# A change to a kernel

A Trainium2 kernel in raw Bass. Each change is traced through the code before it is run; then its result is given, and at the end why.

## The inputs

The reference program's inputs, by name, type and shape:

~~~text
L0_attn_x: float32 [8, 512, 128]
L0_attn_fw_Win: float32 [128, 512]
L0_attn_fw_convw: float32 [256, 4]
L0_attn_fw_convb: float32 [256]
L0_attn_fw_Wx: float32 [256, 40]
L0_attn_fw_Wdt: float32 [8, 256]
L0_attn_fw_bdt: float32 [256]
L0_attn_fw_Alog: float32 [256, 16]
L0_attn_fw_D: float32 [256]
L0_attn_fw_Wout: float32 [256, 128]
L0_attn_bw_Win: float32 [128, 512]
L0_attn_bw_convw: float32 [256, 4]
L0_attn_bw_convb: float32 [256]
L0_attn_bw_Wx: float32 [256, 40]
L0_attn_bw_Wdt: float32 [8, 256]
L0_attn_bw_bdt: float32 [256]
L0_attn_bw_Alog: float32 [256, 16]
L0_attn_bw_D: float32 [256]
L0_attn_bw_Wout: float32 [256, 128]
L0_attn_fwn_w: float32 [128]
L0_attn_fwn_b: float32 [128]
L0_attn_fin_w: float32 [128]
L0_attn_fin_b: float32 [128]
L0_attn_ff_W1: float32 [128, 256]
L0_attn_ff_b1: float32 [256]
L0_attn_ff_W2: float32 [256, 128]
L0_attn_ff_b2: float32 [128]
L0_ffn_w1_w: float32 [512, 128]
L0_ffn_w1_s: float32 [512]
L0_ffn_w2_w: float32 [512, 128]
L0_ffn_w2_s: float32 [512]
L0_ffn_h1_w: float32 [512, 512]
L0_ffn_h1_s: float32 [512]
L0_ffn_h2_w: float32 [512, 512]
L0_ffn_h2_s: float32 [512]
L0_ffn_w3_w: float32 [128, 512]
L0_ffn_w3_s: float32 [128]
L1_attn_wq: float32 [128, 1024]
L1_attn_wk_down: float32 [128, 64]
L1_attn_wv_down: float32 [128, 64]
L1_attn_wk_up: float32 [32, 128]
L1_attn_wv_up: float32 [32, 128]
L1_attn_wo: float32 [1024, 128]
L1_ffn_w_gate: float32 [128, 8]
L1_ffn_w1: float32 [8, 128, 256]
L1_ffn_w3: float32 [8, 128, 256]
L1_ffn_w2: float32 [8, 256, 128]
~~~

## The kernel

This version passes the check below. Parts that the changes do not touch are left out, as marked.

~~~python
import itertools
from contextlib import ExitStack
import numpy as np
import concourse.bass as bass
from concourse import mybir
F32 = mybir.dt.float32
BF16 = mybir.dt.bfloat16
U32 = mybir.dt.uint32
ALU = mybir.AluOpType
ACT = mybir.ActivationFunctionType
AX = mybir.AxisListType
P = 128
T = 512
TT = T // P
D = 128
DI = 256
NH = DI // P
S = 16
R = 8
CU = P // S
NJ = 32 // CU
KC = 4
NU = NH * 16
HID = 512
NC = HID // P
HEADS, KV, LAT = 8, 2, 32
REP = HEADS // KV
E, EH = 8, 256
EPS = 1e-5
SMALL = 0.008
MASKED = -3.0e38
C_ID, C_CEN, C_MEAN, C_RED, C_MASK, C_LT, C_PICK, C_END = 0, 128, 256, 384, 512, 640, 704, 708
# ... lines 33 to 44 left out
    return c
PER = dict(
    x_in=16, kept=16 * 4, stored=16, **{f"ring{i}": 16 * 8 for i in range(8)},
    full_h=12, full_d=3, full=0, y_red=16, att=10,
    xT=1, xkeep=1, z=4, u=4, xd=2, cut=32, brep=32, crep=32, brow=2, absd=4, rpos=4, expd=4, third=4,
    logd=4, series=4, dt=4, du=4, bset=2,
    dA=64, dbu=64, scan=64, hc=64, yskip=4, gated=4, resid=2, sq=6, rstd=6, norm=6,
    s=1, relu=2, a1=4, h0=4, g1=4, g2=4,
    qT=2, kT=4, kz=1, vlat=1, smax=16, split=2, mT=1, pexp=10, rz=2, yT=2,
    x3=1, lg=1, gmax=1, gexp=1, gates=1, ea=16, eh=16, eo=8, acc=8, mv=1, trs=1, outn=1,
    logv=7, lnz=2, dve_m=12, dve_r=15,
)
UNITS = 2 * NU
RING = 8
REDUCE_LAG = 7
AHEAD = 3
WRAP_SCAN, WRAP_REDUCE, WRAP_GATE = 0, 2, 3
DT_SLOT = {1: (4, 5), 2: (22, 23), 3: (38, 39)}
GATE_SLOT = {21: 0, 37: 1, 53: 2}
TILES = ((0, 3), (1, 2))
MAXIMA = 2 * REP * 2
def maximum(i):
    return i // (2 * REP), i // 2 % REP, i % 2
def rounds():
    units = [[(t, j) for t in tiles for j in range(t + 1)] for tiles in TILES]
    return [(k, pair) for k in range(KV) for pair in zip(*units)]
ROUNDS = rounds()
LAST = len(ROUNDS) // KV
def expert_steps():
    for pair in range(0, E + 2, 2):
        yield from (("gate", e) for e in (pair, pair + 1) if e < E)
        yield from (("down", e - 2) for e in (pair, pair + 1) if e >= 2)
        yield from (("up", e) for e in (pair, pair + 1) if e < E)
HEAD = [["xT"], ["xi00", "xi01"], ["z00", "z01"], ["x0"], ["dtp0"], [], ["xi10", "xi11"], ["z10", "z11"], ["x1"]]
HEAD_INDEX = {name: i for i, name in enumerate(itertools.chain(*HEAD))}
HEAD_PIECES = {"zero": HEAD[:6], "one": HEAD[6:], "keep": [[]]}
def freed_head(name):
    half = 2 * int(name[-2]) + int(name[-1]) + 1 if name[0] in "xz" and len(name) > 2 else 0
    if name == "xT":
        return "xT", 1
    if name[:2] == "xi":
        return "u", half
    if name == "dtp0":
        return "rpos", 1
    return ("z", half) if name[0] == "z" else ("xd", int(name[1]) + 1)
def rest_uses():
    uses = [[("mo0", "norm", 1), ("mo1", "norm", 2)], [("var0", "rstd", 1), ("var1", "rstd", 2)],
            [("ff0", "relu", 1), ("ff1", "relu", 2)], [("mo2", "norm", 3)], [("var2", "rstd", 3)],
            [("mo3", "norm", 4)], [("var3", "rstd", 4)]]
    for c in range(0, NC, 2):
        uses += [[(f"a{c}", "a1", c + 1), (f"a{c + 1}", "a1", c + 2)], [(f"b{c}", "h0", c + 1), (f"b{c + 1}", "h0", c + 2)]]
    uses += [[(f"g1_{c}", "g1", c + 1)] for c in range(NC)]
    uses += [[(f"g2_{c}", "g2", c + 1)] for c in range(NC)]
    uses += [[("fo", "resid", 1)], [("var4", "rstd", 5)]]
    uses += [[("q0", "qT", 1), ("q1", "qT", 2)], [("k", "kT", 4), ("v", "vlat", 1)]]
    uses += [[(f"s{i}", "smax", i + 1)] for i in range(MAXIMA)] + [[("mT", "mT", 1)]]
    for i in range(len(ROUNDS) + 1):
        uses += [[(f"e{i}", "pexp", i + 1)] if i < len(ROUNDS) else []]
        if i % LAST == 1:
            uses[-1] += [(f"att{i // LAST}", "yT", i // LAST + 1)]
    uses += [[("ao", "resid", 2)], [("var5", "rstd", 6)]]
    uses += [[("x3", "x3", 1), ("lg", "lg", 1)]]
    for step, e in expert_steps():
        if step == "gate":
            uses += [[(f"ea{e}{c}", "ea", 2 * e + c + 1) for c in range(2)]]
        elif step == "up":
            uses += [[(f"eb{e}{c}", "eh", 2 * e + c + 1) for c in range(2)]]
        else:
            uses += [[(f"eo{e}", "eo", e + 1)]]
    return uses + [[], []]
REST = rest_uses()
REST_INDEX = {name: i for i, name in enumerate(name for step in REST for name, _, _ in step if name[:3] != "att")}
PER["full"] = len(REST_INDEX)
STEP = {name: k for k, step in enumerate(REST) for name, _, _ in step}
HOOKS = {0: ("one",), 1: ("one",), 2: ("one",), 6: ("keep",), STEP["fo"]: ("zero",), STEP["ao"]: ("zero",),
         STEP["var5"]: ("zero",), STEP["x3"]: ("zero",), STEP["x3"] + 1: ("zero",), STEP["x3"] + 2: ("zero",)}
FINAL_HOOKS = {k: names for k, names in HOOKS.items() if names != ("zero",)}
FIRST_HOOKS = {0: ("one",), 1: ("one",), 2: ("one",), 3: ("keep",), 17: ("zero",), 18: ("zero",), 19: ("zero",), 20: ("zero",),
               21: ("zero",), 22: ("zero",)}
EARLY = dict(mo0="g0", mo1="g1", xi10="g2", xi11="g3", var0="g2", var1="g3", z10="g2", z11="g3", ff0="g0", ff1="g1",
             x1="g2", mo2="g3", var2="g0", mo3="g1", var3="g2")
def section(hooks, zero, rest=True):
    pieces = {name: iter(HEAD_PIECES[name]) for name in HEAD_PIECES}
    turn = itertools.cycle(("g2", "g3"))
    uses = []
    for k, step in enumerate(REST if rest else [[]] * (max(hooks) + 1)):
        if rest and k in (STEP["a0"], STEP["ao"]):
            turn = itertools.cycle(("g3", "g0", "g1", "g2") if k == STEP["a0"] else ("g0", "g1", "g2", "g3"))
        names = [(name, semaphore, count, -1) for name, semaphore, count in step] if rest else []
        for hook in hooks.get(k, ()):
            names += [(name, *freed_head(name), zero if hook == "zero" else 0) for name in next(pieces[hook])]
        for name, *freed in names:
            if name[:3] == "att":
                banks = "g2", "g3"
            elif name[0] == "s":
                banks = ("g0", "g1") if int(name[1:]) % 2 == 0 else ("g2", "g3")
            elif name[0] == "e" and name[1:].isdigit():
                banks = "g0", "g1"
            elif name == "mT":
                banks = ("g0",)
            else:
                banks = (EARLY[name] if rest and name in EARLY else next(turn),)
            uses.append((name, banks, tuple(freed)))
    return uses
def place(uses, before):
    placed, last = {}, dict(before)
    for name, banks, freed in uses:
        waits = list(dict.fromkeys(last[bank] for bank in banks if last[bank]))
        placed[name] = banks, waits, REST_INDEX[name] if name in REST_INDEX else HEAD_INDEX.get(name)
        last.update({bank: freed for bank in banks})
    return placed, last
def later(last):
    return {bank: freed and (freed[0], freed[1] if freed[2] > -1 else PER[freed[0]], freed[2] - 1) for bank, freed in last.items()}
NONE = {f"g{i}": None for i in range(4)}
PROLOGUE, _after = place(section({k: ("zero",) for k in range(6)}, 0, False), NONE)
FIRST, _after = place(section(FIRST_HOOKS, 1, False), _after)
FIRST_LAST = [freed for freed in _after.values() if freed]
_, _after = place(section(HOOKS, 1), NONE)
BODY, _after = place(section(HOOKS, 1), later(_after))
FINAL, _after = place(section(FINAL_HOOKS, 1), later(_after))
FLUSH, _ = place(section({}, 1), later(_after))
WEIGHT = dict(mo0=5.3, var0=2.0, ff0=1.8, mo2=2.6, var2=1.0, mo3=1.8, var3=1.0, a0=2.0, b0=2.0, a2=2.0, b2=2.0, fo=3.6, var4=1.0,
              q0=3.1, k=1.6, mT=0.8, ao=1.8, var5=1.0, x3=1.5)
PIECE = dict(xT=0.9, xi00=7.2, z00=1.9, x0=1.7, dtp0=0.9, xi10=7.2, z10=1.9, x1=1.7)
def weight(k):
    name = REST[k][0][0] if REST[k] else "end"
    if name in WEIGHT:
        return WEIGHT[name]
    if name[:2] in ("g1", "g2"):
        return 3.6
    if name[0] == "s":
        return 1.6
    if name[0] == "e" and name[1:].isdigit():
        return 4.4
    return dict(ea=2.0, eb=2.0, eo=1.9, en=1.0)[name[:2]]
def follow():
    pieces = {name: iter(HEAD_PIECES[name]) for name in HEAD_PIECES}
    cost = [weight(k) + sum(PIECE[piece[0]] for hook in HOOKS.get(k, ()) for piece in [next(pieces[hook])] if piece)
            for k in range(len(REST))]
    steps, k, done = [0] * (WRAP_GATE), 0, 0.0
    each = sum(cost) / (UNITS - WRAP_GATE)
    for n in range(UNITS - WRAP_GATE):
        steps.append(0)
        while k < len(cost) and (done + cost[k] / 2 <= each * (n + 1) or n == UNITS - WRAP_GATE - 1):
            done += cost[k]
            k += 1
            steps[-1] += 1
    return steps
FOLLOW = follow()
TURN_EXTRA = 7
TURN_STEPS = [0] * 6 + [1, 0] * 23 + [0] * (UNITS - 52)
def idle():
    while True:
        yield
def side_by_side(units, rest, steps_of_slot, hooks, pieces):
    k = 0
    for steps in steps_of_slot:
        next(units)
        for _ in range(steps):
            next(rest)
            for name in hooks.get(k, ()):
                next(pieces[name])
            k += 1
def alone(steps):
    for _ in steps:
        pass
def two_layer_kernel(nc, a, out):
    B = a["x"].shape[0]
    with ExitStack() as ctx:
        def sb(name, shape, dt=F32):
            return ctx.enter_context(nc.sbuf_tensor("sb_" + name, shape, dt))
        def psum(name):
            return ctx.enter_context(nc.psum_tensor("ps_" + name, [P, T], F32))
        ps_pair = [ctx.enter_context(nc.psum_tensor(f"ps_pair{i}", [P, 2, T], F32)) for i in range(2)]
        bank = {name: psum(name) for name in ("in0", "in1", "brow", "y")}
        ps_in, ps_brow, ps_y = [bank["in0"], bank["in1"]], bank["brow"], bank["y"]
# ... lines 221 to 223 left out
        cut = nc.dram_tensor("cut_dram", [2, 2 * S, T], F32).ap()
        spread = nc.dram_tensor("spread_dram", [2 * NH, P, 2 * T], F32).ap()
# ... lines 226 to 235 left out
        one = sb("one", [P, 1])
# ... lines 237 to 240 left out
        cols = [sb(f"cols{d}", [P, 3, NH]) for d in range(2)]
        wx = [sb(f"wx{d}", [P, NH, R + 2 * S]) for d in range(2)]
        wdt = sb("wdt", [64 + R, DI])
        A = [sb(f"A{d}", [P, NU]) for d in range(2)]
# ... lines 245 to 271 left out
        xT = xpad[:, KC - 1:KC - 1 + T]
# ... lines 273 to 275 left out
        xd = sb("xd", [64 + R + 2 * S, T])
# ... lines 277 to 279 left out
        tlog = sb("tlog", [P, T])
# ... lines 281 to 307 left out
        x3 = yy[:].rearrange("p (n d) -> p n d", n=TT)
# ... lines 309 to 341 left out
        sem = {n: ctx.enter_context(nc.semaphore(n)) for n in PER}
        w_in = ctx.enter_context(nc.semaphore("w_in"))
        w_later = ctx.enter_context(nc.semaphore("w_later"))
        w_tp = ctx.enter_context(nc.semaphore("w_tp"))
        w_cp = ctx.enter_context(nc.semaphore("w_cp"))
        w_set = ctx.enter_context(nc.semaphore("w_set"))
        w_fold = ctx.enter_context(nc.semaphore("w_fold"))
        w_exp = ctx.enter_context(nc.semaphore("w_exp"))
        w_sum = ctx.enter_context(nc.semaphore("w_sum"))
        block = ctx.enter_context(nc.Block())
        turn_banks = [bank[f"g{i}"] for i in range(2)]
        def first(name):
            return 16 if name in ("x_in", "kept", "stored", "cut", "brep", "crep") or name.startswith("ring") else 1
        def counts(b, base=0):
            def at(ahead):
                def row(name, k):
                    if isinstance(b, int):
                        return max((b + base + ahead) * PER[name] + k + first(name), first(name))
                    more = (base + ahead) * PER[name] + k + first(name)
                    assert more > 0, (name, k, ahead)
                    return b * PER[name] + more
                return row
            return at
        def out_rows(b):
            return out[bass.ds(b, 1)].rearrange("o (n p) d -> p (o n) d", p=P)
        def turned():
            yield from (("alog", d) for d in range(2))
            yield from (("w1", 0), ("w2", 0))
            yield from (("h1", c) for c in range(NC))
            yield from (("h2", c) for c in range(NC))
            yield from (("bias", 0), ("w3", 0), ("wq", 0), ("wq", 1), ("wup", 0), ("wqk", 0), ("wvo", 0), ("wvo", 1))
        TURNED = list(turned())
        TURN = {x: i for i, x in enumerate(TURNED)}
        M_LOADS, R_LOADS = 19, 37
        @block.sync
        def _(sp):
# ... lines 378 to 421 left out
            def sequence(at, nxt, x_next=None):
                def count(row, name, k):
                    value = row(name, k)
                    if not isinstance(value, int):
                        sp.compute_val(value)
                    return value
                def keep(row, hf):
                    sp.wait_ge(sem["du"], row("du", hf + 1))
                    sp.dma_start(spread[hf], dd[:].rearrange("p a t -> p (a t)")).then_inc(sem["kept"], 16)
                def load(row, n):
                    hf, j, q = n // 16, n % 16 // 4, n % 4
                    kept, freed = count(row, "kept", 16 * (hf + 1)), count(row, "scan", n - RING + 1)
                    if n % 16 == 0:
                        sp.wait_ge(sem["kept"], kept)
                    sp.wait_ge(sem["scan"], freed)
                    rows = spread[hf, 32 * q + CU * j:32 * q + CU * (j + 1), :]
                    sp.dma_start(ring[:, n % RING, :, :].rearrange("p a t -> p (a t)"),
                                 rows.unsqueeze(0).broadcast_to([S, CU, 2 * T])
                                 ).then_inc(sem[f"ring{n % RING}"], 16)
                def keep_cut(row, d):
                    made, b_out, c_out = count(row, "xd", d + 1), count(row, "brep", 16 * d), count(row, "crep", 16 * d)
                    sp.wait_ge(sem["xd"], made)
                    sp.wait_ge(sem["brep"], b_out)
                    sp.wait_ge(sem["crep"], c_out)
                    sp.dma_start(cut[d], xd[64 * d + R:64 * d + R + 2 * S, :]).then_inc(sem["cut"], 16)
                def load_cut(row, d):
                    there, b_free, c_free = count(row, "cut", 16 * (d + 1)), count(row, "brow", d), count(row, "hc", NU * d - NU)
                    sp.wait_ge(sem["cut"], there)
                    sp.wait_ge(sem["brow"], b_free)
                    sp.dma_start(brep[:], cut[d, 0:S, :].unsqueeze(1).broadcast_to([S, CU, T])).then_inc(sem["brep"], 16)
                    sp.wait_ge(sem["hc"], c_free)
                    sp.dma_start(crep[d][:], cut[d, S:2 * S, :].unsqueeze(1).broadcast_to([S, CU, T])).then_inc(sem["crep"], 16)
                if x_next is None and nxt:
                    keep_cut(at(0), 0)
                    keep(at(0), 0)
                    load_cut(at(0), 0)
                    return
                for n in range(UNITS):
                    if n % 16 == 14 and n + 2 < UNITS:
                        keep(at(0), (n + 2) // 16)
                    load(at(0), n)
                    if n == 2 and nxt:
                        sp.wait_ge(sem["full_h"], at(0)("full_h", HEAD_INDEX["xT"] + 1))
                        sp.dma_start(xtok[:], x_next.rearrange("o (n p) d -> p (o n) d", p=P)).then_inc(sem["x_in"], 16)
                    elif n == 18:
                        keep_cut(at(0), 1)
                    elif n == 22:
                        load_cut(at(0), 1)
                if nxt:
                    keep_cut(at(1), 0)
                    keep(at(1), 0)
                    load_cut(at(1), 0)
            sequence(counts(0), True)
            sequence(counts(0), True, a["x"][1:2])
            with sp.Fori(0, B - 2) as b:
# ... lines 477 to 479 left out
        def _(pe):
# ... lines 481 to 528 left out
            pe.wait_ge(w_in, 16 * M_LOADS)
            def claim_of(at, tab):
                def claim(name):
                    for semaphore, count, ahead in tab[name][1]:
                        pe.wait_ge(sem[semaphore], at(ahead)(semaphore, count))
                    return bank[tab[name][0][0]]
                return claim
            def dt_product(row, hf):
                d, h = divmod(hf, NH)
                pe.wait_ge(sem["xd"], row("xd", d + 1))
                pe.wait_ge(sem["gated"], row("gated", hf - 1))
                rows = slice(64 * d, 64 * d + R)
                pe.matmul(ps_y[:], wdt[rows, h * P:(h + 1) * P], xd[rows, :], start=True, stop=True
                          ).then_inc(sem["full_d"], 1)
            def reduce(row, k):
                hf, j = divmod(k, 4)
                if j == 0 and hf < 3:
                    pe.wait_ge(sem["rpos"], row("rpos", hf + 2))
                elif j == 0:
                    pe.wait_ge(sem["gated"], row("gated", hf))
                pe.wait_ge(sem["hc"], row("hc", 4 * k + 4))
                for q in range(4):
                    red = const[:, C_RED + 32 * j:C_RED + 32 * j + 32]
                    ins = pe.matmul(ps_y[32 * q:32 * q + 32, :], red, hc[:, (4 * k + q) % 6, :],
                                    start=(j == 0), stop=(j == 3))
                ins.then_inc(sem["y_red"], 1)
            def units(at, prev, nxt):
                for n in range(UNITS):
                    if n == WRAP_REDUCE and prev:
                        reduce(at(-1), UNITS // 4 - 1)
                    for hf, slots in DT_SLOT.items():
                        if n == slots[0]:
                            dt_product(at(0), hf)
                    if n >= REDUCE_LAG and (n - REDUCE_LAG) % 4 == 0:
                        reduce(at(0), (n - REDUCE_LAG) // 4)
                    yield
            def head(at, ahead, d, tab):
                row, claim = at(ahead), claim_of(at, tab)
                def product(name, lhs, rhs, rows=slice(0, P)):
                    o = claim(name)
                    for i, (l, r) in enumerate(zip(lhs, rhs)):
                        ins = pe.matmul(o[rows, :], l, r, start=(i == 0), stop=(i == len(lhs) - 1))
                    ins.then_inc(sem["full_h"], 1)
                def shifted(k):
                    return xpad[:, k:k + T] if d == 0 else xpad[:, T + 2 * (KC - 1) - 1 - k:KC - 2 - k if k < KC - 1 else None:-1][:, 0:T]
                if d == 0:
                    pe.wait_ge(sem["x_in"], row("x_in", 16))
                    o = claim("xT")
                    for n in range(TT):
                        ins = pe.transpose(o[:, n * P:(n + 1) * P], xtok[:, n, :], ident)
                    ins.then_inc(sem["full_h"], 1)
                    yield
                pe.wait_ge(sem["xT"], row("xT", 1))
                for h in range(NH):
                    product(f"xi{d}{h}", [winx[d][:, k, h * P:(h + 1) * P] for k in range(KC)],
                            [shifted(k) for k in range(KC)])
                yield
                for h in range(NH):
                    product(f"z{d}{h}", [winz[d][:, h * P:(h + 1) * P]], [shifted(KC - 1)])
                yield
                pe.wait_ge(sem["u"], row("u", 2 * d + 2))
                product(f"x{d}", [wx[d][:, h, :] for h in range(NH)], [u[d][:, h, :] for h in range(NH)],
                        slice(64 * d, 64 * d + R + 2 * S))
                yield
                if d == 0:
                    pe.wait_ge(sem["xd"], row("xd", 1))
                    product("dtp0", [wdt[0:R, 0:P]], [xd[0:R, :]])
                    yield
                    yield
            def rest(at, tab):
                row, claim = at(-1), claim_of(at, tab)
                def done(ins):
                    ins.then_inc(sem["full"], 1)
                def product(name, lhs, rhs):
                    o = claim(name)
                    for i, (l, r) in enumerate(zip(lhs, rhs)):
                        ins = pe.matmul(o[:], l, r, start=(i == 0), stop=(i == len(lhs) - 1))
                    done(ins)
                pe.wait_ge(sem["xkeep"], row("xkeep", 1))
                pe.wait_ge(sem["gated"], row("gated", 4))
                for d in range(2):
                    product(f"mo{d}", [center] + [wout[d][:, h, :] for h in range(NH)],
                            [xkept[:]] + [gT[d][:, h, :] for h in range(NH)])
                yield
                def variance(n, squares):
                    pe.wait_ge(sem["sq"], row("sq", n + 1))
                    product(f"var{n}", [mean], [squares])
# ... lines 616 to 652 left out
                def group(k, hf):
                    return slice(LAT * (2 * k + hf), LAT * (2 * k + hf + 1))
# ... lines 655 to 700 left out
                def values(i):
                    k, units = ROUNDS[i]
                    if i % LAST == 0:
                        claim(f"att{k}")
                        pe.wait_ge(sem["vlat"], row("vlat", 1))
                    pe.wait_ge(sem["pexp"], row("pexp", i + 1))
                    for hf, (t, j) in enumerate(units):
                        for into, w in ((ps_att, vlat[:, j, k * LAT:(k + 1) * LAT]), (ps_z, ones[:])):
                            for r in range(REP):
                                ins = pe.matmul(into[LAT * r:LAT * (r + 1), t * P:(t + 1) * P], w,
                                                pexp[i % 3][:, hf, r * P:(r + 1) * P],
                                                start=(i % LAST == 0 and hf == 0), stop=(i % LAST == LAST - 1 and hf == 1))
                    ins.then_inc(sem["att"], 1)
# ... lines 714 to 746 left out
                def down(e):
                    o = claim(f"eo{e}")
                    pe.wait_ge(sem["eh"], row("eh", 2 * e + 2))
                    for n in range(TT):
                        for c in range(2):
                            ins = pe.matmul(o[:, n * D:(n + 1) * D], eh[:, e % 2, c, n * P:(n + 1) * P],
                                            ew2[:, e, c, :], start=(c == 0), stop=(c == 1))
                    done(ins)
# ... lines 755 to 784 left out
        def _(act):
            EXP_LN, SILU, GELU = "natural_log_exp_and_others", "silu_and_others", "gelu_and_others"
            loaded = [None]
            def table(name):
                if loaded[0] != name:
                    act.preload_act_table_set(name)
                    loaded[0] = name
# ... lines 792 to 798 left out
            def dt_step(row, hf, made):
                d, h = divmod(hf, NH)
                table(EXP_LN)
                act.wait_ge(sem["dt"], row("dt", hf))
                act.activation(tlog[:], made[:], ACT.Abs, bias=cols[d][:, 1, h:h + 1]
                               ).then_inc(sem["absd"], 1)
                act.wait_ge(sem["absd"], row("absd", hf + 1))
                act.activation(texp[:], tlog[:], ACT.Exp, scale=-1.0).then_inc(sem["expd"], 1)
                act.wait_ge(sem["expd"], row("expd", hf + 1))
                act.wait_ge(sem["kept"], row("kept", 16 * hf))
                act.activation(tser, texp[:], ACT.Identity, scale=1.0 / 3.0, bias=mhalf[:, 0:1]
                               ).then_inc(sem["third"], 1)
                act.activation(tlog[:], texp[:], ACT.Ln, bias=one[:, 0:1]).then_inc(sem["logd"], 1)
            def decay(row, n):
                table(EXP_LN)
                d, m = divmod(n, NU)
                half, j, q = m // 16, m % 16 // 4, m % 4
                g = (4 * half + q) * NJ + j
                act.wait_ge(sem[f"ring{n % RING}"], row(f"ring{n % RING}", 16 * (n // RING + 1)))
                act.activation(ring[:, n % RING, 0, :], ring[:, n % RING, 0, :], ACT.Exp,
                               scale=A[d][:, g:g + 1]).then_inc(sem["dA"], 1)
            def units(at, prev, nxt):
                for n in range(UNITS):
                    for hf, slots in DT_SLOT.items():
                        if n == slots[0]:
                            act.wait_ge(sem["full_d"], at(0)("full_d", hf))
                            dt_step(at(0), hf, ps_y)
                    for m in range(max(2 * n - 1, 0), 2 * n + 1) if n <= AHEAD else (n + AHEAD,):
                        if m < UNITS:
                            decay(at(0), m)
                    yield
            def head(at, ahead, d, tab, prev=True):
                row = at(ahead)
                def full(name):
                    act.wait_ge(sem["full_h"], row("full_h", tab[name][2] + 1))
                    return bank[tab[name][0][0]]
                if d == 0:
                    act.wait_ge(sem["full_h"], row("full_h", HEAD_INDEX["z11"] + 1 - PER["full_h"]))
                    act.activation(xT, full("xT")[:], ACT.Copy).then_inc(sem["xT"], 1)
                    yield
                table(SILU)
                if d == 0:
                    act.wait_ge(sem["gated"], row("gated", 2 - PER["gated"]))
                elif prev:
                    act.wait_ge(sem["full"], at(-1)("full", REST_INDEX["mo1"] + 1))
                for h in range(NH):
                    act.activation(u[d][:, h, :], full(f"xi{d}{h}")[:], ACT.Silu, bias=cols[d][:, 0, h:h + 1]
                                   ).then_inc(sem["u"], 1)
                yield
                table(SILU)
                act.wait_ge(sem["gated"], row("gated", 2 * d - 2))
                for h in range(NH):
                    act.activation(sz[d][:, h, :], full(f"z{d}{h}")[:], ACT.Silu).then_inc(sem["z"], 1)
                yield
                yield
                if d == 0:
                    dt_step(row, 0, full("dtp0"))
                    yield
                    yield
            def keep_x(at, prev):
                if prev:
                    act.wait_ge(sem["full"], at(-1)("full", REST_INDEX["mo3"] + 1))
                act.activation(xkept[:], xT, ACT.Copy).then_inc(sem["xkeep"], 1)
                yield
            def rest(at, tab, out_row):
                row = at(-1)
                def full(name):
                    act.wait_ge(sem["full"], row("full", tab[name][2] + 1))
                    return bank[tab[name][0][0]]
                def square(n, bias):
                    act.activation(sq[:], full(f"mo{n}")[:], ACT.Square, bias=bias).then_inc(sem["sq"], 1)
                def root(n):
                    table(EXP_LN)
                    act.wait_ge(sem["norm"], row("norm", n))
                    act.activation(rstd[:], full(f"var{n}")[:], ACT.Ln, bias=eps[:, 0:1]).then_inc(sem["logv"], 1)
                    table(EXP_LN)
                    act.wait_ge(sem["logv"], row("logv", n + 1))
                    act.activation(rstd[:], rstd[:], ACT.Exp, scale=-0.5).then_inc(sem["rstd"], 1)
# ... lines 877 to 936 left out
                        act.wait_ge(sem["full"], row("full", REST_INDEX[f"e{i}"] + 1))
                        if i >= 3:
                            act.wait_ge(sem["att"], row("att", i - 2))
# ... lines 940 to 943 left out
                        act.wait_ge(sem["att"], row("att", i))
# ... lines 945 to 954 left out
                act.activation(x3.rearrange("p n d -> p (n d)"), full("x3")[:], ACT.Copy).then_inc(sem["x3"], 1)
# ... lines 956 to 996 left out
        def _(dve):
# ... lines 998 to 1012 left out
                def link(ins):
                    links[0] += 1
                    ins.then_inc(w_fold, 1)
                    dve.wait_ge(w_fold, links[0])
# ... lines 1017 to 1058 left out
                    yield
                for _ in range(TURN_EXTRA):
                    yield
            def dt_step(row, hf, k, made=ps_y):
                d, h = divmod(hf, NH)
                def link(i, ins):
                    ins.then_inc(sem["dve_m"], 1)
                    dve.wait_ge(sem["dve_m"], row("dve_m", 3 * hf + i))
                if k == 0:
                    dve.wait_ge(sem["absd"], row("absd", hf + 1))
                    dve.tensor_scalar(tpos[:], made[:], cols[d][:, 1, h:h + 1], 0.0,
                                      ALU.add, ALU.max).then_inc(sem["rpos"], 1)
                elif k == 1:
                    dve.wait_ge(sem["series"], row("series", hf + 1))
                    link(1, dve.scalar_tensor_tensor(dd[:, 0, :], tser, 1.0, texp[:], ALU.add, ALU.mult))
                    dve.wait_ge(sem["logd"], row("logd", hf + 1))
                    link(2, dve.tensor_scalar(tsel, texp[:], SMALL, None, ALU.is_gt))
                    dve.memset(tick[:], 0.0)
                    link(3, dve.copy_predicated(dd[:, 0, :], tsel, tlog[:]))
                    dve.tensor_tensor(dd[:, 0, :], dd[:, 0, :], tpos[:], ALU.add).then_inc(sem["dt"], 1)
                    dve.wait_ge(sem["dt"], row("dt", hf + 1))
                    dve.tensor_tensor(dd[:, 1, :], dd[:, 0, :], u[d][:, h, :], ALU.mult
                                      ).then_inc(sem["du"], 1)
            def drive(row, n):
                if n % NU == 0:
                    dve.wait_ge(sem["brep"], row("brep", 16 * (n // NU + 1)))
                    dve.wait_ge(sem["dbu"], row("dbu", n))
                    dve.tensor_copy(ps_brow[:], brep[:]).then_inc(sem["brow"], 1)
                    dve.wait_ge(sem["brow"], row("brow", n // NU + 1))
                dve.wait_ge(sem["scan"], row("scan", n - 1))
                dve.wait_ge(sem[f"ring{n % RING}"], row(f"ring{n % RING}", 16 * (n // RING + 1)))
                dve.tensor_tensor(ps_in[n % 2][:], ring[:, n % RING, 1, :], ps_brow[:], ALU.mult
                                  ).then_inc(sem["dbu"], 1)
            def scan(row, n):
                dve.wait_ge(sem["dbu"], row("dbu", n + 1))
                dve.wait_ge(sem["dA"], row("dA", n + 1))
                dve.wait_ge(sem["hc"], row("hc", n - 3))
                dve.tensor_tensor_scan(hst[:, n % 4, :], ring[:, n % RING, 0, :], ps_in[n % 2][:], 0.0,
                                       ALU.mult, ALU.add).then_inc(sem["scan"], 1)
            def gate(at, ahead, hf, prev):
                row = at(ahead)
                d, h = divmod(hf, NH)
                dve.wait_ge(sem["y_red"], row("y_red", 4 * hf + 4))
                dve.scalar_tensor_tensor(ps_y[:], u[d][:, h, :], cols[d][:, 2, h:h + 1], ps_y[:],
                                         ALU.mult, ALU.add).then_inc(sem["yskip"], 1)
                dve.wait_ge(sem["yskip"], row("yskip", hf + 1))
                if d == 0 and prev:
                    dve.wait_ge(sem["full"], at(ahead - 1)("full", REST_INDEX["mo0"] + 1))
                o = gT[d][:, h, :] if d == 0 else gT[d][:, h, ::-1]
                dve.tensor_tensor(o, ps_y[:], sz[d][:, h, :], ALU.mult).then_inc(sem["gated"], 1)
            def units(at, prev, nxt):
                for n in range(UNITS):
                    for hf, slots in DT_SLOT.items():
                        if n in slots:
                            dt_step(at(0), hf, slots.index(n))
                    drive(at(0), n)
                    if n >= 1:
                        scan(at(0), n - 1)
                    elif prev:
                        scan(at(-1), UNITS - 1)
                    if n in GATE_SLOT:
                        gate(at, 0, GATE_SLOT[n], prev)
                    elif n == WRAP_GATE and prev:
                        gate(at, -1, 3, prev)
                    yield
            def head(at, ahead, d, tab):
                row = at(ahead)
                for _ in range(3 if d == 0 else 2):
                    yield
                rows = slice(64 * d, 64 * d + R + 2 * S)
                dve.wait_ge(sem["cut"], row("cut", 16 * d - 16))
                dve.wait_ge(sem["full_h"], row("full_h", tab[f"x{d}"][2] + 1))
                dve.tensor_copy(xd[rows, :], bank[tab[f"x{d}"][0][0]][rows, :]).then_inc(sem["xd"], 1)
                yield
                if d == 0:
                    for k in range(2):
                        dt_step(row, 0, k, bank[tab["dtp0"][0][0]])
                        yield
            def rest(at, tab):
                row = at(-1)
                def use(name):
                    return bank[tab[name][0][0]]
                def full(name):
                    dve.wait_ge(sem["full"], row("full", tab[name][2] + 1))
                    return use(name)
                links = [0]
                def link(ins):
                    links[0] += 1
                    ins.then_inc(sem["dve_r"], 1)
                    dve.wait_ge(sem["dve_r"], row("dve_r", links[0]))
                def scaled(n, dst):
                    dve.wait_ge(sem["rstd"], row("rstd", n + 1))
                    if n in (2, 3):
                        ins = dve.scalar_tensor_tensor(dst, use(f"mo{n}")[:], cb[:, n - 2:n - 1], rstd[:], ALU.add, ALU.mult)
                    else:
                        ins = dve.tensor_tensor(dst, use(f"mo{n}")[:] if n < 2 else res[:], (res if n == 1 else rstd)[:], ALU.mult)
                    return ins.then_inc(sem["norm"], 1)
# ... lines 1156 to 1178 left out
                dve.tensor_tensor(res[:], full("fo")[:], xn[:, 0, :], ALU.add).then_inc(sem["resid"], 1)
# ... lines 1180 to 1189 left out
                def split(tl):
                    m = nmax[:, tl, :, :, :].rearrange("p r k h -> p r (k h)")
                    hi, mid, lo = (nsplit[:, tl, :, :, part] for part in range(3))
                    dve.wait_ge(sem["smax"], row("smax", (tl + 1) * MAXIMA // 2))
                    link(dve.tensor_copy(hi, m))
                    link(dve.tensor_tensor(m, m, hi, ALU.subtract))
                    link(dve.tensor_copy(mid, m))
                    dve.tensor_tensor(lo, m, mid, ALU.subtract).then_inc(sem["split"], 1)
# ... lines 1198 to 1200 left out
                    dve.wait_ge(sem["full"], row("full", REST_INDEX[f"s{i}"] + 1))
# ... lines 1202 to 1214 left out
                dve.tensor_tensor(res[:], full("ao")[:], xn[:, 1, :], ALU.add).then_inc(sem["resid"], 1)
# ... lines 1216 to 1231 left out
                def more_gates():
                    link(dve.tensor_tensor(cgt, cgt, ceq, ALU.add))
                    link(dve.tensor_reduce(rank[:], cgt, AX.X, ALU.add))
                    dve.wait_ge(sem["gexp"], row("gexp", 1))
                    link(dve.scalar_tensor_tensor(gsel[:], rank[:], 2.0, lexp[:], ALU.is_lt, ALU.mult))
                    link(dve.tensor_reduce(gsum[:], gsel[:], AX.X, ALU.add))
                    link(dve.reciprocal(gsum[:], gsum[:]))
                    dve.tensor_tensor(gates[:], gsel[:], gsum[:].unsqueeze(2).broadcast_to([P, TT, E]), ALU.mult
                                      ).then_inc(sem["gates"], 1)
# ... lines 1241 to 1245 left out
                            dve.wait_ge(sem["full"], row("full", REST_INDEX[f"eo{e - 2}"] + 1))
# ... lines 1247 to 1294 left out
        def _(pool):
# ... lines 1296 to 1298 left out
            pool.memset(xpad[:], 0.0).then_inc(w_set, 1)
            def dt_step(row, hf):
                pool.wait_ge(sem["third"], row("third", hf + 1))
                pool.tensor_tensor(tser, tser, texp[:], ALU.mult).then_inc(sem["series"], 1)
            def read_out(row, n):
                if n % NU == 0:
                    pool.wait_ge(sem["crep"], row("crep", 16 * (n // NU + 1)))
                pool.wait_ge(sem["scan"], row("scan", n + 1))
                pool.wait_ge(sem["y_red"], row("y_red", (n - 6) // 4 + 1 if n >= 6 else 0))
                pool.tensor_tensor(hc[:, n % 6, :], hst[:, n % 4, :], crep[n // NU][:], ALU.mult
                                   ).then_inc(sem["hc"], 1)
            def head(at, ahead):
                for _ in range(4):
                    yield
                dt_step(at(ahead), 0)
                yield
                yield
            def units(at, prev, nxt):
                for n in range(UNITS):
                    for hf, slots in DT_SLOT.items():
                        if n == slots[0]:
                            dt_step(at(0), hf)
                    if n >= 1:
                        read_out(at(0), n - 1)
                    elif prev:
                        read_out(at(-1), UNITS - 1)
                    yield
            def rest(at):
                row = at(-1)
                for _ in range(21):
                    yield
                pool.wait_ge(sem["full"], row("full", REST_INDEX["fo"] + 1))
                pool.tensor_tensor(nought[:], nought[:], nought[:], ALU.mult)
                pool.memset(kz[:], 0.0).then_inc(sem["kz"], 1)
                for _ in range(2 + MAXIMA + 1 + len(ROUNDS) + 1):
                    yield
                for _ in range(3):
                    yield
                for step, e in expert_steps():
                    if step == "down":
                        if e == 0:
                            pool.wait_ge(sem["x3"], row("x3", 1))
                        else:
                            pool.wait_ge(sem["acc"], row("acc", e))
                        pool.wait_ge(sem["eo"], row("eo", e + 1))
                        pool.tensor_tensor(acc, gy[:, e % 2, :, :], x3 if e == 0 else acc, ALU.add
                                           ).then_inc(sem["acc"], 1)
                    yield
                yield
                yield
            at = counts(0)
            alone(head(at, 0))
            side_by_side(units(at, False, True), idle(), TURN_STEPS, FIRST_HOOKS, dict(one=idle(), zero=head(at, 1), keep=idle()))
            with pool.Fori(0, B - 2) as b:
                at = counts(b, 1)
                side_by_side(units(at, True, True), rest(at), FOLLOW, HOOKS, dict(one=idle(), zero=head(at, 1), keep=idle()))
            at = counts(B - 1)
            side_by_side(units(at, True, False), rest(at), FOLLOW, {}, {})
            at = counts(B)
            read_out(at(-1), UNITS - 1)
            alone(rest(at))
_PRE = {"L0_attn_": "", "L0_ffn_": "", "L1_attn_": "", "L1_ffn_": ""}
def _short(name):
    for pre in _PRE:
        if name.startswith(pre):
            short = name[len(pre):]
            return "e" + short if pre == "L1_ffn_" and short in ("w1", "w2", "w3") else short
    return name
def kernel(**inputs):
# ... lines 1368 to 1373 left out
    for name, value in list(inputs.items()) + [("const", constants())]:
# ... lines 1375 to 1377 left out
        args[_short(name)] = nc.dram_tensor(key, v.shape, _mybir.dt.from_np(v.dtype), kind="ExternalInput").ap()
    shape = inputs["L0_attn_x"].shape
    out = nc.dram_tensor("out_dram", shape, F32, kind="ExternalOutput").ap()
# ... lines 1381 to 1384 left out
~~~

## The check

Each version is built for the chip and then run in the instruction-level simulator with its race detector on. The run must end, and the outputs must be finite and agree with the reference within bounds. A version can fail by a data race, a semaphore race, a deadlock, NaN or inf, wrong values, a read of memory that it has not written, or a refusal by the build. The simulator fills memory that was never written with NaN and refuses most reads of bytes that still belong to an earlier tile.

## Change 1, to the kernel above

~~~diff
--- before.py
+++ after.py
@@ -45,7 +45,7 @@
     return c
 PER = dict(
     x_in=16, kept=16 * 4, stored=16, **{f"ring{i}": 16 * 8 for i in range(8)},
-    full_h=12, full_d=3, full=0, y_red=16, att=10,
+    full_h=15, full=0, y_red=16, att=10,
     xT=1, xkeep=1, z=4, u=4, xd=2, cut=32, brep=32, crep=32, brow=2, absd=4, rpos=4, expd=4, third=4,
     logd=4, series=4, dt=4, du=4, bset=2,
     dA=64, dbu=64, scan=64, hc=64, yskip=4, gated=4, resid=2, sq=6, rstd=6, norm=6,
@@ -58,8 +58,8 @@
 RING = 8
 REDUCE_LAG = 7
 AHEAD = 3
+KEEP_AT = {16: 2, 24: 3}
 WRAP_SCAN, WRAP_REDUCE, WRAP_GATE = 0, 2, 3
-DT_SLOT = {1: (4, 5), 2: (22, 23), 3: (38, 39)}
 GATE_SLOT = {21: 0, 37: 1, 53: 2}
 TILES = ((0, 3), (1, 2))
 MAXIMA = 2 * REP * 2
@@ -75,17 +75,18 @@
         yield from (("gate", e) for e in (pair, pair + 1) if e < E)
         yield from (("down", e - 2) for e in (pair, pair + 1) if e >= 2)
         yield from (("up", e) for e in (pair, pair + 1) if e < E)
-HEAD = [["xT"], ["xi00", "xi01"], ["z00", "z01"], ["x0"], ["dtp0"], [], ["xi10", "xi11"], ["z10", "z11"], ["x1"]]
+HEAD = [["xT"], ["xi00", "xi01"], ["z00", "z01"], ["x0"], ["dtp0"], [], ["dtp1"], [],
+        ["xi10", "xi11"], ["z10", "z11"], ["x1"], ["dtp2"], [], ["dtp3"], []]
 HEAD_INDEX = {name: i for i, name in enumerate(itertools.chain(*HEAD))}
-HEAD_PIECES = {"zero": HEAD[:6], "one": HEAD[6:], "keep": [[]]}
+HEAD_PIECES = {"zero": HEAD[:8], "one": HEAD[8:], "keep": [[]]}
 def freed_head(name):
     half = 2 * int(name[-2]) + int(name[-1]) + 1 if name[0] in "xz" and len(name) > 2 else 0
     if name == "xT":
         return "xT", 1
     if name[:2] == "xi":
         return "u", half
-    if name == "dtp0":
-        return "rpos", 1
+    if name[:3] == "dtp":
+        return "rpos", int(name[3]) + 1
     return ("z", half) if name[0] == "z" else ("xd", int(name[1]) + 1)
 def rest_uses():
     uses = [[("mo0", "norm", 1), ("mo1", "norm", 2)], [("var0", "rstd", 1), ("var1", "rstd", 2)],
@@ -116,11 +117,11 @@
 REST_INDEX = {name: i for i, name in enumerate(name for step in REST for name, _, _ in step if name[:3] != "att")}
 PER["full"] = len(REST_INDEX)
 STEP = {name: k for k, step in enumerate(REST) for name, _, _ in step}
-HOOKS = {0: ("one",), 1: ("one",), 2: ("one",), 6: ("keep",), STEP["fo"]: ("zero",), STEP["ao"]: ("zero",),
-         STEP["var5"]: ("zero",), STEP["x3"]: ("zero",), STEP["x3"] + 1: ("zero",), STEP["x3"] + 2: ("zero",)}
+HOOKS = {0: ("one",), 1: ("one",), 2: ("one",), STEP["a0"]: ("one",), STEP["b0"]: ("one",), STEP["g1_1"]: ("one",),
+         STEP["g1_2"]: ("one",), 6: ("keep",), STEP["fo"]: ("zero",), STEP["ao"]: ("zero",),
+         STEP["var5"]: ("zero",), STEP["x3"]: ("zero",), **{STEP["x3"] + i: ("zero",) for i in (1, 2, 14, 15)}}
 FINAL_HOOKS = {k: names for k, names in HOOKS.items() if names != ("zero",)}
-FIRST_HOOKS = {0: ("one",), 1: ("one",), 2: ("one",), 3: ("keep",), 17: ("zero",), 18: ("zero",), 19: ("zero",), 20: ("zero",),
-               21: ("zero",), 22: ("zero",)}
+FIRST_HOOKS = {**{k: ("one",) for k in (0, 1, 2, 4, 5, 7, 8)}, 3: ("keep",), **{k: ("zero",) for k in range(17, 25)}}
 EARLY = dict(mo0="g0", mo1="g1", xi10="g2", xi11="g3", var0="g2", var1="g3", z10="g2", z11="g3", ff0="g0", ff1="g1",
              x1="g2", mo2="g3", var2="g0", mo3="g1", var3="g2")
 def section(hooks, zero, rest=True):
@@ -156,7 +157,7 @@
 def later(last):
     return {bank: freed and (freed[0], freed[1] if freed[2] > -1 else PER[freed[0]], freed[2] - 1) for bank, freed in last.items()}
 NONE = {f"g{i}": None for i in range(4)}
-PROLOGUE, _after = place(section({k: ("zero",) for k in range(6)}, 0, False), NONE)
+PROLOGUE, _after = place(section({k: ("zero",) for k in range(8)}, 0, False), NONE)
 FIRST, _after = place(section(FIRST_HOOKS, 1, False), _after)
 FIRST_LAST = [freed for freed in _after.values() if freed]
 _, _after = place(section(HOOKS, 1), NONE)
@@ -165,7 +166,7 @@
 FLUSH, _ = place(section({}, 1), later(_after))
 WEIGHT = dict(mo0=5.3, var0=2.0, ff0=1.8, mo2=2.6, var2=1.0, mo3=1.8, var3=1.0, a0=2.0, b0=2.0, a2=2.0, b2=2.0, fo=3.6, var4=1.0,
               q0=3.1, k=1.6, mT=0.8, ao=1.8, var5=1.0, x3=1.5)
-PIECE = dict(xT=0.9, xi00=7.2, z00=1.9, x0=1.7, dtp0=0.9, xi10=7.2, z10=1.9, x1=1.7)
+PIECE = dict(xT=0.9, xi00=7.2, z00=1.9, x0=1.7, dtp0=0.9, dtp1=0.9, dtp2=0.9, dtp3=0.9, xi10=7.2, z10=1.9, x1=1.7)
 def weight(k):
     name = REST[k][0][0] if REST[k] else "end"
     if name in WEIGHT:
@@ -191,8 +192,8 @@
             steps[-1] += 1
     return steps
 FOLLOW = follow()
-TURN_EXTRA = 7
-TURN_STEPS = [0] * 6 + [1, 0] * 23 + [0] * (UNITS - 52)
+TURN_EXTRA = 9
+TURN_STEPS = [0] * 5 + [1] * 9 + [0] + [1, 0] * 14 + [0] * 16 + [1, 0, 1, 0]
 def idle():
     while True:
         yield
@@ -455,10 +456,15 @@
                     keep_cut(at(0), 0)
                     keep(at(0), 0)
                     load_cut(at(0), 0)
+                    keep(at(0), 1)
                     return
                 for n in range(UNITS):
-                    if n % 16 == 14 and n + 2 < UNITS:
-                        keep(at(0), (n + 2) // 16)
+                    if n in KEEP_AT:
+                        keep(at(0), KEEP_AT[n])
+                    if n == 60 and nxt:
+                        keep_cut(at(1), 0)
+                        keep(at(1), 0)
+                        load_cut(at(1), 0)
                     load(at(0), n)
                     if n == 2 and nxt:
                         sp.wait_ge(sem["full_h"], at(0)("full_h", HEAD_INDEX["xT"] + 1))
@@ -468,9 +474,7 @@
                     elif n == 22:
                         load_cut(at(0), 1)
                 if nxt:
-                    keep_cut(at(1), 0)
-                    keep(at(1), 0)
-                    load_cut(at(1), 0)
+                    keep(at(1), 1)
             sequence(counts(0), True)
             sequence(counts(0), True, a["x"][1:2])
             with sp.Fori(0, B - 2) as b:
@@ -533,18 +537,9 @@
                         pe.wait_ge(sem[semaphore], at(ahead)(semaphore, count))
                     return bank[tab[name][0][0]]
                 return claim
-            def dt_product(row, hf):
-                d, h = divmod(hf, NH)
-                pe.wait_ge(sem["xd"], row("xd", d + 1))
-                pe.wait_ge(sem["gated"], row("gated", hf - 1))
-                rows = slice(64 * d, 64 * d + R)
-                pe.matmul(ps_y[:], wdt[rows, h * P:(h + 1) * P], xd[rows, :], start=True, stop=True
-                          ).then_inc(sem["full_d"], 1)
             def reduce(row, k):
                 hf, j = divmod(k, 4)
-                if j == 0 and hf < 3:
-                    pe.wait_ge(sem["rpos"], row("rpos", hf + 2))
-                elif j == 0:
+                if j == 0:
                     pe.wait_ge(sem["gated"], row("gated", hf))
                 pe.wait_ge(sem["hc"], row("hc", 4 * k + 4))
                 for q in range(4):
@@ -556,9 +551,6 @@
                 for n in range(UNITS):
                     if n == WRAP_REDUCE and prev:
                         reduce(at(-1), UNITS // 4 - 1)
-                    for hf, slots in DT_SLOT.items():
-                        if n == slots[0]:
-                            dt_product(at(0), hf)
                     if n >= REDUCE_LAG and (n - REDUCE_LAG) % 4 == 0:
                         reduce(at(0), (n - REDUCE_LAG) // 4)
                     yield
@@ -590,9 +582,10 @@
                 product(f"x{d}", [wx[d][:, h, :] for h in range(NH)], [u[d][:, h, :] for h in range(NH)],
                         slice(64 * d, 64 * d + R + 2 * S))
                 yield
-                if d == 0:
-                    pe.wait_ge(sem["xd"], row("xd", 1))
-                    product("dtp0", [wdt[0:R, 0:P]], [xd[0:R, :]])
+                rows = slice(64 * d, 64 * d + R)
+                for h in range(NH):
+                    pe.wait_ge(sem["xd"], row("xd", d + 1))
+                    product(f"dtp{NH * d + h}", [wdt[rows, h * P:(h + 1) * P]], [xd[rows, :]])
                     yield
                     yield
             def rest(at, tab):
@@ -800,7 +793,7 @@
                 d, h = divmod(hf, NH)
                 table(EXP_LN)
                 act.wait_ge(sem["dt"], row("dt", hf))
-                act.activation(tlog[:], made[:], ACT.Abs, bias=cols[d][:, 1, h:h + 1]
+                act.activation(tlog[:], made()[:], ACT.Abs, bias=cols[d][:, 1, h:h + 1]
                                ).then_inc(sem["absd"], 1)
                 act.wait_ge(sem["absd"], row("absd", hf + 1))
                 act.activation(texp[:], tlog[:], ACT.Exp, scale=-1.0).then_inc(sem["expd"], 1)
@@ -819,10 +812,6 @@
                                scale=A[d][:, g:g + 1]).then_inc(sem["dA"], 1)
             def units(at, prev, nxt):
                 for n in range(UNITS):
-                    for hf, slots in DT_SLOT.items():
-                        if n == slots[0]:
-                            act.wait_ge(sem["full_d"], at(0)("full_d", hf))
-                            dt_step(at(0), hf, ps_y)
                     for m in range(max(2 * n - 1, 0), 2 * n + 1) if n <= AHEAD else (n + AHEAD,):
                         if m < UNITS:
                             decay(at(0), m)
@@ -851,8 +840,8 @@
                     act.activation(sz[d][:, h, :], full(f"z{d}{h}")[:], ACT.Silu).then_inc(sem["z"], 1)
                 yield
                 yield
-                if d == 0:
-                    dt_step(row, 0, full("dtp0"))
+                for hf in range(NH * d, NH * d + NH):
+                    dt_step(row, hf, lambda: full(f"dtp{hf}"))
                     yield
                     yield
             def keep_x(at, prev):
@@ -1059,7 +1048,7 @@
                     yield
                 for _ in range(TURN_EXTRA):
                     yield
-            def dt_step(row, hf, k, made=ps_y):
+            def dt_step(row, hf, k, made):
                 d, h = divmod(hf, NH)
                 def link(i, ins):
                     ins.then_inc(sem["dve_m"], 1)
@@ -1108,9 +1097,6 @@
                 dve.tensor_tensor(o, ps_y[:], sz[d][:, h, :], ALU.mult).then_inc(sem["gated"], 1)
             def units(at, prev, nxt):
                 for n in range(UNITS):
-                    for hf, slots in DT_SLOT.items():
-                        if n in slots:
-                            dt_step(at(0), hf, slots.index(n))
                     drive(at(0), n)
                     if n >= 1:
                         scan(at(0), n - 1)
@@ -1130,9 +1116,9 @@
                 dve.wait_ge(sem["full_h"], row("full_h", tab[f"x{d}"][2] + 1))
                 dve.tensor_copy(xd[rows, :], bank[tab[f"x{d}"][0][0]][rows, :]).then_inc(sem["xd"], 1)
                 yield
-                if d == 0:
+                for hf in range(NH * d, NH * d + NH):
                     for k in range(2):
-                        dt_step(row, 0, k, bank[tab["dtp0"][0][0]])
+                        dt_step(row, hf, k, bank[tab[f"dtp{hf}"][0][0]])
                         yield
             def rest(at, tab):
                 row = at(-1)
@@ -1307,17 +1293,15 @@
                 pool.wait_ge(sem["y_red"], row("y_red", (n - 6) // 4 + 1 if n >= 6 else 0))
                 pool.tensor_tensor(hc[:, n % 6, :], hst[:, n % 4, :], crep[n // NU][:], ALU.mult
                                    ).then_inc(sem["hc"], 1)
-            def head(at, ahead):
-                for _ in range(4):
-                    yield
-                dt_step(at(ahead), 0)
-                yield
-                yield
+            def head(at, ahead, d):
+                for _ in range(4 if d == 0 else 3):
+                    yield
+                for hf in range(NH * d, NH * d + NH):
+                    dt_step(at(ahead), hf)
+                    yield
+                    yield
             def units(at, prev, nxt):
                 for n in range(UNITS):
-                    for hf, slots in DT_SLOT.items():
-                        if n == slots[0]:
-                            dt_step(at(0), hf)
                     if n >= 1:
                         read_out(at(0), n - 1)
                     elif prev:
@@ -1347,13 +1331,13 @@
                 yield
                 yield
             at = counts(0)
-            alone(head(at, 0))
-            side_by_side(units(at, False, True), idle(), TURN_STEPS, FIRST_HOOKS, dict(one=idle(), zero=head(at, 1), keep=idle()))
+            alone(head(at, 0, 0))
+            side_by_side(units(at, False, True), idle(), TURN_STEPS, FIRST_HOOKS, dict(one=head(at, 0, 1), zero=head(at, 1, 0), keep=idle()))
             with pool.Fori(0, B - 2) as b:
                 at = counts(b, 1)
-                side_by_side(units(at, True, True), rest(at), FOLLOW, HOOKS, dict(one=idle(), zero=head(at, 1), keep=idle()))
+                side_by_side(units(at, True, True), rest(at), FOLLOW, HOOKS, dict(one=head(at, 0, 1), zero=head(at, 1, 0), keep=idle()))
             at = counts(B - 1)
-            side_by_side(units(at, True, False), rest(at), FOLLOW, {}, {})
+            side_by_side(units(at, True, False), rest(at), FOLLOW, FINAL_HOOKS, dict(one=head(at, 0, 1), keep=idle()))
             at = counts(B)
             read_out(at(-1), UNITS - 1)
             alone(rest(at))
~~~

### Trace

1. The diff, in order.
- `PER`: `full_h` goes from 12 to 15 and `full_d` is removed.
- `KEEP_AT` is added and `DT_SLOT` removed.
- `HEAD` gains dtp1, dtp2, dtp3 and empty pieces, and is split 8 and 7. `freed_head` frees a dtp bank by `rpos`.
- `HOOKS` and `FIRST_HOOKS` get four more "one" and two more "zero" entries. The prologue has 8 pieces.
- `PIECE` is extended, `TURN_EXTRA` goes from 7 to 9, and `TURN_STEPS` is rewritten.
- SP: `keep(1)` moves to the prologue or the end of a batch, keeps 2 and 3 to n = 16 and 24, and the next batch's cut work to n = 60.
- PE: `dt_product` is removed, and `reduce` at j = 0 always waits on `gated`, never on `rpos`. The dt products use the g banks.
- ACT, DVE, Pool: `dt_step` moves from `units` to `head`. Pool's `head` takes `d`.

2. Counts of the head. The names are xT, xi00, xi01, z00, z01, x0, dtp0, dtp1 (8) and xi10, xi11, z10, z11, x1, dtp2, dtp3 (7), total 15, matching `full_h=15`. "zero" has 8 pieces: xT, xi, z, x0, dtp0, [], dtp1, []. PE's `head` for d=0 yields 1+1+1+1+2+2 = 8, Pool's 4+4 = 8, DVE's 3+1+4 = 8. For d=1, Pool gives 3+4 = 7, DVE 2+1+4 = 7, and PE 3+4 = 7. `FIRST_HOOKS` has "one" at 0, 1, 2, 4, 5, 7, 8 (7) and "zero" at 17..24 (8). These agree.

3. `made()`: does the lambda see a late `hf`? `dt_step(row, hf, lambda: full(f"dtp{hf}"))` calls it before returning, while `hf` is still current. Closed.

4. Can keep 1 and keep 2 confuse the wait at load 16? `keep(at(0), 2)` waits `du` for 3 steps. Step 2 needs ACT past `row("kept", 16 * hf)` = 32 plus the first 16, so keep 1 has landed before keep 2 is issued. The full DMA count is waited for, which is what the Trainium skill demands for landed data. No foreign increment can fill it.

5. `spread[0]` is rewritten at n = 60. Load 59 waited for scan 52, which follows the ring waits of loads 0..15, so those reads are over. `spread[1]` is rewritten after load 63, likewise. `spread[2]` and `spread[3]` at n = 16 and 24 were last read in the previous batch, whose loads the scans had consumed.

6. `ps_y` without the rpos wait: the dt products have left `ps_y`, so only `reduce` and `gate` use it. `reduce` with j = 0 waits `gated` for hf, which is the last reader. The removed `gated hf-1` wait belonged to a write that is gone. A dtp bank is released by `rpos`; DVE reads it after `absd`, so ACT's read is also over.

7. Does SP stall at n = 16 in the first batch? With `TURN_STEPS`, slots 5..13 run k = 0..8. dtp2 is at k=4 (slot 9) and its second DVE half at slot 10; dtp3 is at k=7 and 8 (slots 12, 13). Slot 13 needs few loads, and load 15 needs 8 scans, done at slot 8. Keep 2 can be issued, then step 3 can run. No cycle.

8. Length of `TURN_STEPS`. `NH` = 256/128 = 2, `NU` = 32, `UNITS` = 64. Old: 6 + 46 + (64 - 52) = 64. New: `[0] * 5 + [1] * 9 + [0] + [1, 0] * 14 + [0] * 16 + [1, 0, 1, 0]` gives 5 + 9 + 1 + 28 + 16 + 4 = 63. The ones number 9 + 14 + 2 = 25, so k = 0..24 all happen and the hooks are complete. But is slot 63 reached?

9. `side_by_side` does `for steps in steps_of_slot: next(units)`. The first `next` runs n = 0 to its yield, and the 63rd runs n = 62. The body for n = 63 is never traced, and nothing drains the generator afterwards. Pool's printed call is `side_by_side(units(at, False, True), idle(), TURN_STEPS, FIRST_HOOKS, ...)`. In that batch Pool therefore emits `read_out` for 0..61 only; `read_out(at(0), 62)` sat in slot 63.

10. Pool then enters the loop with base 1. At n = 0, `read_out(at(-1), 63)` is its 63rd increment of `hc`, so hc reaches 63 above its first value at most. It waits for `scan` 64 completed. If DVE's first-batch call, in lines left out, uses the same list, DVE has skipped `drive(63)` and `scan(62)`. Its loop starts with `drive(at(0), 0)`, which waits `row("dbu", 0)` = 64 + 1 = 65. Only 63 increments plus the first 1 exist, that is 64, and DVE itself is the only incrementer. It waits for ever, and Pool with it.

11. If DVE nevertheless ran all 64 slots, does Pool still stop? At n = 1 of the loop it does `read_out(at(0), 0)`, waiting `row("y_red", 0)` = 16 + 1 = 17, all 16 reductions. Reduction 15 waits `row("hc", 64)` = 65, but hc stands at 64 and only Pool raises it. Pool waits on PE and PE on Pool. A hang follows from the printed Pool lines alone. If PE uses the same list it also loses `reduce(14)`, since (63 - 7) % 4 = 0, which leaves y_red one short again.

12. Does something fail earlier? Up to slot 62 of the first batch all waits match steps 4 to 7. Skipping slot 63 removes accesses and adds none. SP's loads 0..63 need scan 56 at most, so SP gets past. No unordered access or unwritten read shows before the stall. At the build, the generators simply end short, and no printed assertion compares the list with `UNITS`.

13. Weighing: the rearranged keeps, banks and dt steps hold up. The 63-entry list is one slot short, which leaves `hc` (and `dbu`, `scan`, `y_red` where the same list is used) one below what the second batch waits for, on every schedule. The expected first failure is a deadlock at the start of the loop's first trip.

Verdict before the run: it deadlocks (chance of passing: 3 in 100).

### Result

The version deadlocked.

~~~text
DeadlockException: Deadlock detected!
simulate(): machine quiescent with 24 timeline(s) still parked — deadlock:
  Core 0: DVE waits for an instruction of its own.
  The program has branches, so an instruction said to be still to come may never run.
  Core 0: DVE is stuck at I-5514 (TensorCopy, kernel.py:1075): dbu (Sem134) is 64 and must be >= 65. DVE I-5528 (TensorTensor, kernel.py:1079) would add 1, but comes 4 instructions after this wait, on the same engine; 127 more instructions would add to it.
  Core 0: ACT is stuck at I-3646 (Activation, kernel.py:811): ring6 (Sem109) is 144 and must be >= 160. SP I-406 (DMACopy, kernel.py:439) would add 16, but SP is stuck at it; 15 mo
~~~

## Trying a fix

Steps 8 to 10 found it: `TURN_STEPS` has 63 entries for 64 `UNITS`. The message's DVE wait is that `drive(at(0), 0)`: `dbu` holds 1 + 63 = 64 and needs 65. A repair supplies slot 63; a trailing 0 leaves every other slot in place.

~~~diff
--- before.py
+++ after.py
@@ -194,5 +194,5 @@
 FOLLOW = follow()
 TURN_EXTRA = 9
-TURN_STEPS = [0] * 5 + [1] * 9 + [0] + [1, 0] * 14 + [0] * 16 + [1, 0, 1, 0]
+TURN_STEPS = [0] * 5 + [1] * 9 + [0] + [1, 0] * 14 + [0] * 16 + [1, 0, 1, 0, 0]
 def idle():
     while True:
~~~

The list now has 64 entries and still 25 ones, so `drive(63)`, `scan(62)`, `read_out(62)` and `reduce(14)` are traced and `dbu` reaches 65. Slots 0 to 62 keep their order. The risk is the loop, which the stall hid: keep 2 needs dtp2 before load 16. By `FOLLOW`, dtp2 falls in slots 10 and 11 and dtp3 in 14 and 15, early enough. Aliases in left-out lines remain a risk; passing is likely. Chance of passing: 80 in 100.

The patched version passed the check.

The run confirms the cause: with 64 entries the check passes, the loop included, though the patched version was not run on a chip. The patch cures the fault, adds no wait beyond those of slot 63 itself and gives up no part of the change. That DVE and PE read this list rests on left-out calls; the run fits it. An extra 0 in the `[0] * 16` run would also make 64 entries.

## Why change 1 failed

The rule comes from the code: `side_by_side` calls `next(units)` once per entry, so the list must have one entry per unit, since `counts` adds the full `PER` figure for each batch. Before the change the tail `[0] * (UNITS - 52)` tied the length to `UNITS`; the rewritten list spells its length out. A chip would hang too, because the wait cannot be satisfied.

The trace in hindsight. Steps 8 to 10 decided it. Step 10 was conditional on left-out lines ("If DVE's first-batch call, in lines left out, uses the same list"); the message fits that condition. Step 11's fallback, Pool and PE waiting on each other over `hc`, was not run, since DVE stopped first. That fallback does not follow "from the printed Pool lines alone": it also needs PE's printed `reduce`, which waits on `hc`. Step 7 was thin: "Slot 13 needs few loads" leaves out that ACT's `decay` there takes unit 16, which needs load 16 and so keep 2; keep 2 needs only the third `du`, from slot 10, so its closure stands. The patched version, which differs only in the list, met none of the faults that steps 3 to 7 ruled out, within the simulator.

To carry over. When a hand-written schedule list drives generators one entry per unit, add up its length against the unit count as well as its number of ones. One missing slot can leave per-batch semaphore counts short for the next batch.
